# A change to a kernel

A Trainium2 kernel in raw Bass. Each change is traced through the code before it is run; then its result is given, and at the end why.

## The inputs

From the reference program:

~~~python
kernel_name = 'mk_xattn_ffn_d2_seqx_r8_496b78'
~~~

The reference program's inputs, by name, type and shape:

~~~text
x: float32 [64, 64, 256]
ctx_2048: float32 [64, 64, 256]
mask_BxS2_ik0: int32 [64, 64]
L0_xattn_W_q: float32 [64, 512]
L0_xattn_W_kv: float32 [64, 1024]
L0_xattn_W_out: float32 [512, 64]
L0_xattn_b_out: float32 [64]
L0_ffn_gate_w: float32 [16, 256]
L0_ffn_w1: float32 [16, 64, 256]
L0_ffn_w2: float32 [16, 256, 64]
L0_ffn_w3: float32 [16, 64, 256]
L0_ffn_ws_gate: float32 [256, 256]
L0_ffn_ws_up: float32 [256, 256]
L0_ffn_ws_down: float32 [256, 256]
L0_ffn_shared_gate_w: float32 [1, 256]
L1_xattn_Wq: float32 [256, 256]
L1_xattn_bq: float32 [256]
L1_xattn_Wk: float32 [256, 256]
L1_xattn_bk: float32 [256]
L1_xattn_Wv: float32 [256, 256]
L1_xattn_bv: float32 [256]
L1_xattn_Wo: float32 [256, 256]
L1_xattn_bo: float32 [256]
L1_xattn_ln_gamma: float32 [256]
L1_xattn_ln_beta: float32 [256]
L1_xattn_residual_scale: float32 []
L1_ffn_gate_w: float32 [32, 256]
L1_ffn_gate_b: float32 [32]
L1_ffn_w_gate: float32 [32, 256, 128]
L1_ffn_b_gate: float32 [32, 128]
L1_ffn_w_up: float32 [32, 256, 128]
L1_ffn_b_up: float32 [32, 128]
L1_ffn_w_down: float32 [32, 128, 256]
L1_ffn_b_down: float32 [32, 256]
~~~

## The kernel

This version passes the check below. Parts that the changes do not touch are left out, as marked.

~~~python
import concourse.bass as bass
from concourse import mybir
from contextlib import ExitStack
F32 = mybir.dt.float32
BF16 = mybir.dt.bfloat16
I32 = mybir.dt.int32
ALU = mybir.AluOpType
ACT = mybir.ActivationFunctionType
AX = mybir.AxisListType
P = 128
B, S, H = 64, 64, 256
T = B * S
NT = T // P
KT = H // P
EPS = 1e-5
A_HEADS = 8
# ... lines 17 to 38 stand in the diff
    def __call__(self, name, shape, dt=F32):
        words = 1
        for n in shape[1:]:
            words *= n
        first = self.used
        self.used += words
        view = self.whole[0:shape[0], first:first + words]
        if dt != F32:
            view = view.bitcast(dt)
        if len(shape) == 2:
            return view
        dims = dict(zip("abcdef", shape[1:]))
        return view.rearrange(f"p ({' '.join(dims)}) -> p {' '.join(dims)}", **dims)
class Stages:
    def __init__(self, ctx, nc, name, words):
        self.ctx, self.nc = ctx, nc
        self.semaphores = []
        ctx.callback(self.clear)
        self.arena = ctx.enter_context(nc.sbuf_tensor(f"{name}_arena", [P, words], F32))
        self.banks = ctx.enter_context(nc.psum_tensor(f"{name}_banks", [P, 8, 512], F32))
    def clear(self):
        self.nc.clear_and_free_semaphores(self.semaphores)
        self.nc.all_engine_barrier()
    def retire(self, count):
        self.nc.clear_and_free_semaphores(self.semaphores[:count])
        del self.semaphores[:count]
class Stage:
    def __init__(self, stages, name, arena=None):
        self.stages, self.nc, self.name = stages, stages.nc, name
        self.arena = stages.arena if arena is None else arena
        self.used = [0]
    def part(self, name):
        part = Stage(self.stages, name, self.arena)
        part.used = self.used
        return part
    def sbuf(self, name, shape, dt=F32):
        if dt != F32:
            return self.stages.ctx.enter_context(self.nc.sbuf_tensor(f"{self.name}_{name}", shape, dt))
        words = 1
        for n in shape[1:]:
            words *= n
        first = self.used[0]
        self.used[0] += words
        view = self.arena[0:shape[0], first:first + words]
        if len(shape) == 2:
            return view
        dims = dict(zip("abcdef", shape[1:]))
        return view.rearrange(f"p ({' '.join(dims)}) -> p {' '.join(dims)}", **dims)
    def bank(self, first, count=1):
        return self.stages.banks[:, first, :] if count == 1 else self.stages.banks[:, first:first + count, :]
    def sem(self, name):
# ... lines 90 to 139 stand in the diff
    ph = Stage(stages, "attn0")
    ph.used[0] = first
    x_sb, a_dup, b_dup, ctx_d, ident = sb["x"], sb["a_dup"], sb["b_dup"], sb["ctx_d"], sb["ident"]
    xn = ph.sbuf("xn", [P, 2, A_N])
    total = ph.sbuf("row_sum", [P, 1])
# ... lines 145 to 160 left out
    loaded = [ph.sem("tile_loaded0"), ph.sem("tile_loaded1")]
# ... lines 162 to 172 left out
    def done(eng, s, it, per, index):
        if isinstance(it, int):
            if it * per + index >= 0:
                eng.wait_ge(s, it * per + index + 1)
        else:
            eng.wait_ge(s, it * per + (index + 1))
# ... lines 179 to 184 left out
    def tile_loaded(eng, it, t):
        eng.wait_ge(loaded[t % 2], 32 * (t // 2 + 1))
    def rows_loaded(eng, t):
        eng.wait_ge(x_loaded[t % 3], 16 * (t // 3 + 1))
# ... lines 189 to 194 left out
    def _(sp):
        def load(it, t):
            tile = it * 2 + t
            for c in range(2):
                sp.dma_start(ctx_d[c * S:(c + 1) * S, t % 2, :, :],
                             ins["ctx"][bass.ds(tile * 2, 2), :, :].rearrange("b s n -> s b n"))\
                  .then_inc(loaded[t % 2], 16)
        def load_rows(t):
            sp.dma_start(x_sb[:, bass.ds(t, 1), :].rearrange("p a n -> p (a n)"),
# ... lines 204 to 212 stand in the diff
            step_done(sp, s_made, 0, 2 * TILE * t + 2 * TILE - 1)
            load(0, t + 2)
            if t + 3 < NT:
                load_rows(t + 3)
    @block.tensor
    def _(pe):
        def queries_values(it, p):
            t, c = p // TILE, p % TILE
            kt, part = c % KT, c // KT
# ... lines 222 to 233 stand in the diff
                                        b_dup[half, part * A_N:(part + 1) * A_N], start=True, stop=True)
            last.then_inc(qv_made, 1)
        def scores(it, n):
            p, b = n // 2, n % 2
            pair_done(pe, q_ready, it, p)
            step_done(pe, exp_ready, it, n - 2)
            for qt in range(2):
                for h in range(2):
                    half = slice(h * S, (h + 1) * S)
                    last = nc.tensor.matmul(ps_s[:, b, 2 * h + qt, :], q_sb[half, p % 2, b, qt * P:(qt + 1) * P],
                                            ctx_d[half, p // TILE % 2, b, :], start=True, stop=True)
            last.then_inc(s_made, 1)
        def transposes(it, n):
# ... lines 247 to 252 stand in the diff
                        half = slice(d * S, (d + 1) * S)
                        last = nc.tensor.transpose(ps_t[:, d, kt, c * S:(c + 1) * S],
                                                   prob[half, n % 4, c, kt * P:(kt + 1) * P], ident[half, half])
            last.then_inc(t_made, 1)
        def outputs(it, p):
# ... lines 258 to 262 left out
            for h in range(2):
                head = p % TILE * 2 + h
                for kt in range(KT):
                    for b in range(2):
                        last = nc.tensor.matmul(ps_qo[b * S:(b + 1) * S, 0, 0:A_N],
                                                vb[:, p // TILE % 2, kt, b, head * S:(head + 1) * S],
                                                prob_t[:, p % 2, b, kt, 2 * h:2 * h + 2, :],
                                                start=(h == 0 and kt == 0), stop=(h == 1 and kt == KT - 1))
            last.then_inc(o_made, 1)
        def period(it, r):
            if exists(it, r + 1):
# ... lines 274 to 279 stand in the diff
                transposes(it, 2 * r)
            if exists(it, r - 1):
                outputs(it, r - 1)
            if exists(it, r):
# ... lines 284 to 286 left out
    def _(act):
# ... lines 288 to 291 left out
        def copy_values(it, v):
            t, c = v // TILE, v % TILE
            kt, part = c % KT, c // KT
# ... lines 295 to 310 left out
        def norm_apply(it, t):
# ... lines 312 to 314 left out
            nc.scalar.activation(xn[:, t % 2, :], tile, ACT.Identity, bias=shift[:, 0:1], scale=rstd[:, 0:1])\
                .then_inc(xn_ready, 1)
        def exps(it, n):
            step_done(act, max_ready, it, n)
            step_done(act, t_made, it, n - 4)
            step_done(act, rsum_ready, it, n - 2)
            for c in range(4):
# ... lines 322 to 327 stand in the diff
                copy_values(it, r + 2)
            if r % TILE == 1 and exists(it, r + TILE - 1):
                norm_apply(it, r // TILE + 1)
            for b in range(2):
# ... lines 332 to 340 left out
    def _(dve):
# ... lines 342 to 349 left out
        def copy_transposed(it, n):
            step_done(dve, t_made, it, n)
            pair_done(dve, o_made, it, n // 2 - 2)
            nc.vector.tensor_copy(prob_t[:, n // 2 % 2, n % 2, :, :, :].rearrange("p k c (d s) -> p d (k c) s", d=2),
                                  ps_t[:, :, :, :].rearrange("p d k (c s) -> p d (k c) s", s=S)).then_inc(t_ready, 1)
        def residual(it, p):
            tile = x_sb[:, bass.ds(it * 2 + p // TILE, 1), :].rearrange("p a n -> p (a n)")
# ... lines 357 to 362 stand in the diff
                nc.vector.tensor_tensor(tile, ps_qo[:, 0, 0:A_N], tile, ALU.add).then_inc(x_ready, 1)
        def period(it, r):
            if exists(it, r + 1):
                maxima(it, 2 * r + 2)
# ... lines 367 to 370 left out
                reciprocals(it, 2 * r + 2)
            if exists(it, r - 1) and r < TOTAL:
                residual(it, r - 1)
            if exists(it, r):
# ... lines 375 to 380 stand in the diff
    def _(pool):
        def normalise(it, n):
            step_done(pool, rsum_ready, it, n)
            nc.gpsimd.tensor_tensor(prob[:, n % 4, :, :], prob[:, n % 4, :, :],
                                    rsum[:, n % 2, :].unsqueeze(2).to_broadcast([P, 4, A_N]),
                                    ALU.mult).then_inc(prob_ready, 1)
        def mean(it, t):
            tile_done(pool, total_ready, it, t)
            tile_done(pool, shift_ready, it, t - 1)
            nc.gpsimd.tensor_tensor(negmean[:, :], total[:, :], over_n[:, 0:1], ALU.mult).then_inc(mean_ready, 1)
        def inverse_deviation(it, t):
            tile_done(pool, squares_ready, it, t)
            tile_done(pool, rstd_ready, it, t - 1)
# ... lines 394 to 399 stand in the diff
            tile_done(pool, rstd_ready, it, t)
            nc.gpsimd.tensor_tensor(shift[:, :], negmean[:, :], rstd[:, :], ALU.mult).then_inc(shift_ready, 1)
# ... lines 402 to 407 stand in the diff
                mean(it, r // TILE + 2)
            if r % TILE == 0 and exists(it, r + TILE):
                inverse_deviation(it, r // TILE + 1)
                mean_shift(it, r // TILE + 1)
# ... lines 412 to 414 left out
    def finished(eng):
        pair_done(eng, x_ready, 0, TOTAL - 1)
    return ending[0], finished
# ... lines 418 to 423 left out
class Moe:
    def __init__(self, nc, name, experts, top, inner):
        self.name, self.E, self.K, self.I = name, experts, top, inner
        self.CAP = T + P
        self.NB = (T * top + experts * (P - 1)) // P + 1
        self.NB += -self.NB % 8
        self.spare = self.NB - T * top // P
        assert self.spare * P <= self.CAP
        rows = experts * self.CAP + self.spare * P
        self.rows_in = nc.dram_tensor(name + "_rows_in", (rows, RW), F32, kind="Internal").ap()
        self.by_token = nc.dram_tensor(name + "_by_token", (DUMP + P, H), F32, kind="Internal").ap()
    def tables(self, ctx, nc, views=None):
        def sbt(name, shape, dt):
            if views is not None and dt != BF16:
                return views(name, shape, dt)
            return ctx.enter_context(nc.sbuf_tensor(self.name + name, shape, dt))
        E, K = self.E, self.K
        self.place = sbt("_place", [P, NG, K, GT], I32)
        self.weight = sbt("_weight", [P, NG, K, GT], F32)
        self.chosen = sbt("_chosen", [P, NT, K], F32)
        self.iota = sbt("_iota", [P, GT * K, E], F32)
        self.region = sbt("_region", [P, GT, E], F32)
        self.total = sbt("_total", [P, E], BF16)
        self.block_expert = sbt("_block_expert", [1, self.NB], I32)
        self.block_row = sbt("_block_row", [1, self.NB], I32)
        self.pad_row = sbt("_pad_row", [1, E], I32)
def zero_operands(ph, block, nc, sb, w_down0, inner):
    zeroed = ph.sem("operands_zeroed")
    @block.vector
    def _(dve):
# ... lines 454 to 467 stand in the diff
        nc.gpsimd.memset(sb["zeros"][:, :], 0.0).then_inc(made, 1)
        nc.gpsimd.iota(sb["block_iota"][:, :], pattern=[[1, 256]], base=0, channel_multiplier=0,
                       allow_small_or_imprecise_dtypes=True).then_inc(made, 1)
        pool.wait_ge(made, 5)
        nc.gpsimd.affine_select(out=sb["before"][:, :], in_=sb["before"][:, :], compare_op=ALU.is_gt, fill=0.0,
                                base=0, pattern=[[1, P]], channel_multiplier=-1).then_inc(made, 1)
        nc.gpsimd.affine_select(out=sb["upto"][:, :], in_=sb["upto"][:, :], compare_op=ALU.is_ge, fill=0.0,
                                base=0, pattern=[[1, P]], channel_multiplier=-1).then_inc(made, 1)
        for m in moes:
            nc.gpsimd.iota(m.iota[:, :, :], pattern=[[0, GT * m.K], [1, m.E]], base=0, channel_multiplier=0,
                           allow_small_or_imprecise_dtypes=True).then_inc(made, 1)
            nc.gpsimd.iota(m.region[:, :, :], pattern=[[0, GT], [m.CAP, m.E]], base=0, channel_multiplier=0,
                           allow_small_or_imprecise_dtypes=True).then_inc(made, 1)
            nc.gpsimd.iota(m.place[:, :, :, :], pattern=[[GT * P * m.K, NG], [1, m.K], [P * m.K, GT]], base=0,
                           channel_multiplier=m.K).then_inc(made, 1)
# ... lines 483 to 496 stand in the diff
class Tables:
    def __init__(self, ph, m, bias):
        E, NB = m.E, m.NB
        self.bias = bias
        self.first = ph.sbuf("first_blocks", [E, NB])
        self.of_block = ph.sbuf("expert_of_block", [E, NB])
        self.bias_made = ph.sem("block_bias_made")
        self.count = ph.sbuf("count", [E, 4])
        self.count_i = ph.sbuf("count_i", [E, 1], I32)
        self.blocks = ph.sbuf("blocks", [E, 1])
        self.below = ph.sbuf("below", [E, NB])
        self.row = ph.sbuf("row", [1, 3, NB])
        self.pe_done = ph.sem("tables_products")
        self.dve_done = ph.sem("tables_steps")
        self.tables_ready = ph.sem("tables_ready")
        self.padded = [ph.sem("padding_written0"), ph.sem("padding_written1")]
class Entered:
    def __init__(self, m, tb, later_written, later_count):
        self.m, self.tb, self.later_written, self.later_count = m, tb, later_written, later_count
    def tables(self, eng):
        eng.wait_ge(self.tb.dve_done, 9 if self.tb.bias is None else 12)
    def __call__(self, pool):
        self.tables(pool)
        if self.tb.bias is not None:
            pool.wait_ge(self.tb.bias_made, 2)
        for padding_written in self.tb.padded:
            pool.wait_ge(padding_written, 16 * (self.m.E // 2))
        pool.wait_ge(self.later_written, self.later_count)
def table_products(nc, sb, m, tb, ps):
    E, NB = m.E, m.NB
    def counts(pe):
        nc.tensor.matmul(ps[0][0:E, 0:1], m.total[:, :], sb["ones"][:, 0:1], start=True, stop=True)
        nc.tensor.matmul(ps[1][0:1, 0:E], sb["ones"][:, 0:1], m.total[:, :], start=True, stop=True).then_inc(tb.pe_done, 1)
    def ends(pe):
        pe.wait_ge(tb.dve_done, 4)
        nc.tensor.matmul(ps[2][0:E, 0:1], sb["upto"][0:E, 0:E], tb.blocks[:, :], start=True, stop=True).then_inc(tb.pe_done, 1)
    def blocks_below(pe):
        pe.wait_ge(tb.dve_done, 5)
        nc.tensor.matmul(ps[3][0:1, 0:NB], sb["onesf"][0:E, 0:1], tb.below[:, :], start=True, stop=True)
        nc.tensor.matmul(ps[3][0:1, 256:256 + NB], tb.blocks[:, :], tb.below[:, :], start=True, stop=True).then_inc(tb.pe_done, 1)
    return counts, ends, blocks_below
def table_steps(nc, sb, m, tb, ps):
    E, NB = m.E, m.NB
    count, count_i, blocks, below, row = tb.count, tb.count_i, tb.blocks, tb.below, tb.row
    pe_done, dve_done, tables_ready = tb.pe_done, tb.dve_done, tb.tables_ready
    def sizes(dve):
        dve.wait_ge(pe_done, 1)
        nc.vector.tensor_scalar(count[:, 0:1], ps[0][0:E, 0:1], float(P - 1), None, ALU.add).then_inc(dve_done, 1)
        nc.vector.tensor_tensor(m.pad_row[:, :], ps[1][0:1, 0:E], m.region[0:1, 0, :], ALU.add).then_inc(tables_ready, 1)
# ... lines 546 to 551 left out
    def blocks_before(dve):
        dve.wait_ge(pe_done, 2)
        nc.vector.tensor_copy(count[:, 1:2], ps[2][0:E, 0:1]).then_inc(tables_ready, 1)
        dve.wait_ge(tables_ready, 2)
        nc.vector.tensor_scalar(below[:, :], sb["block_iota"][0:E, 0:NB], count[:, 1:2], None, ALU.is_ge).then_inc(dve_done, 1)
    def rows(dve):
        dve.wait_ge(pe_done, 3)
        nc.vector.tensor_scalar(m.block_expert[:, :], ps[3][0:1, 0:NB], float(E - 1), None, ALU.min).then_inc(dve_done, 1)
        nc.vector.tensor_scalar(row[:, 0, :], ps[3][0:1, 0:NB], float(m.CAP), None, ALU.mult).then_inc(dve_done, 1)
        nc.vector.tensor_tensor(row[:, 1, :], sb["block_iota"][0:1, 0:NB], ps[3][0:1, 256:256 + NB], ALU.subtract).then_inc(dve_done, 1)
# ... lines 562 to 577 left out
    def _(act):
        pad(act, mybir.EngineType.Activation, 1)
    @block.sync
    def _(sp):
        pad(sp, mybir.EngineType.SP, 0)
        for s in tb.padded:
            sp.wait_ge(s, 16 * (E // 2))
def block_tables(block, nc, sb, m, tb, ps, counts_final):
    E, NB = m.E, m.NB
# ... lines 587 to 591 left out
    def _(pe):
        counts_final(pe)
        counts(pe)
        ends(pe)
        blocks_below(pe)
        if tb.bias is not None:
            pe.wait_ge(dve_done, 12)
            for u in range(2):
                last = nc.tensor.matmul(ps[0][0:m.I, u * 256:u * 256 + NB], tb.bias[:, u, :], tb.of_block[:, :], start=True, stop=True)
            last.then_inc(tb.bias_made, 1)
    @block.vector
    def _(dve):
        sizes(dve)
        blocks_before(dve)
        rows(dve)
        if tb.bias is not None:
            nc.vector.tensor_tensor(count[:, 2:3], count[:, 1:2], blocks[:, :], ALU.subtract).then_inc(dve_done, 1)
            dve.wait_ge(dve_done, 10)
            nc.vector.tensor_scalar(tb.first[:, :], sb["block_iota"][0:E, 0:NB], count[:, 2:3], None, ALU.is_ge).then_inc(dve_done, 1)
            dve.wait_ge(dve_done, 11)
            nc.vector.tensor_tensor(tb.of_block[:, :], tb.first[:, :], below[:, :], ALU.subtract).then_inc(dve_done, 1)
            dve.wait_ge(tb.bias_made, 1)
            nc.vector.tensor_copy(m.block_bias[:, :, :], ps[0][0:m.I, :].rearrange("p (u n) -> p u n", u=2)[:, :, 0:NB])\
                .then_inc(tb.bias_made, 1)
            dve.wait_ge(tb.bias_made, 2)
    table_pads(block, nc, sb, m, tb)
ALPHA, LIMIT = 1.702, 7.0
def experts(stages, block, nc, sb, m, w_gu, w_down, bias, entered):
    NB, I = m.NB, m.I
    HALVES = P // I
    BODY, RING, OUTS, TAILS = 6, 4, 8, 16
    ph = Stage(stages, f"{m.name}_experts")
# ... lines 624 to 626 left out
    gate = ph.sbuf("gate", [P, 2, 2 // HALVES, P])
# ... lines 628 to 655 left out
    def half(b):
# ... lines 657 to 659 left out
    def block_experts(engine_type):
        loaded = {}
        def of_pair(it, r):
            first = r // 2 * 2
# ... lines 664 to 670 left out
    def _(sp):
        top = m.E * m.CAP + (m.spare - 1) * P
        entered.tables(sp)
        def load(r):
            _, at = nc.values_load_multi_w_load_instructions(
                m.block_row[0:1, 2 * r:2 * r + 2], (mybir.EngineType.SP,), min_val=0,
                max_val=top, skip_runtime_bounds_check_because="block_tables makes rows of whole blocks")
            if r == 0:
                sp.wait_ge(opened, 1)
            if r >= BODY:
                sp.wait_ge(tails_kept, r - BODY + 1)
            for b in range(2):
                sp.dma_start(rows[:, r % BODY, b, :], m.rows_in[bass.ds(at[b], P), :]).then_inc(rows_loaded[r % BODY], 16)
        for r in range(NP):
            load(r)
# ... lines 686 to 804 left out
    def _(pool):
        for s in dict.fromkeys((x_made, x_ready, w_ready, gu_made, gate_ready, gu_used, function_ready, a_ready, y_made, y_ready)):
            pool.sem_inc(s, LD)
        entered(pool)
        pool.sem_inc(opened, 1)
        def store(it, r):
            done(pool, y_ready, it, r)
            pool.sem_inc(passed, 1)
            for b in range(2):
                place = dest[:, r % TAILS, b:b + 1].bitcast(I32)
                pool.indirect_dma_start(m.by_token, bass.IndirectOffsetOnAxis(ap=place, axis=0),
                                        outs[:, r % OUTS, b, :], None, bounds_check=T * m.K - 1, oob_is_err=False)\
                    .then_inc(rows_stored[r % OUTS], 16)
        for r in range(NP):
            store(0, r)
# ... lines 820 to 823 left out
class Routing:
    def __init__(self, ph, nc, sb, m, wg, bias):
        ph = ph.part(f"{m.name}_routing")
        E, K = m.E, m.K
        self.nc, self.sb, self.m, self.wg, self.bias = nc, sb, m, wg, bias
# ... lines 829 to 834 left out
        self.mask = ph.sbuf("mask", [P, GT, E], BF16)
# ... lines 836 to 840 left out
        self.ps = ph.bank(7)
# ... lines 842 to 848 left out
        self.steps = ph.sem("routing_steps")
# ... lines 850 to 868 left out
    def choose(self, dve, it, q, done):
        nc, m, K, E = self.nc, self.m, self.m.K, self.m.E
        done(dve, self.logits_made, it, q)
        ps = self.ps[:, 0:GT * self.W].rearrange("p (j e) -> p j e", j=GT)
# ... lines 873 to 921 left out
        nc, sb, m, E = self.nc, self.sb, self.m, self.m.E
# ... lines 923 to 925 left out
            nc.tensor.matmul(out, sb["before"][:, :], self.mask[:, j, :], start=True, stop=False)
# ... lines 927 to 980 left out
def shared_expert(stages, block, nc, sb, m, w, last_residual, finished, retired, later, later_written, written_before):
    ph = Stage(stages, "shared")
    DEPTH = 4
# ... lines 984 to 1018 left out
    def _(sp):
        sp.wait_ge(opened, 1)
        sp.wait_ge(later_written, written_before)
        for into, source in later:
            sp.dma_start(into, source).then_inc(later_written, 16)
# ... lines 1024 to 1194 left out
def norm_statistics(nc, dve, x_sb, it, q, stats, mv, vare, norm_steps, passed):
    base = it * 6 + 3 * q
    for j in range(GT):
        last = nc.vector.bn_stats(stats[:, j, :], x_sb[:, bass.ds((it * 2 + q) * GT + j, 1), :].rearrange("p a n -> p (a n)"))
# ... lines 1199 to 1202 left out
        last = nc.vector.bn_aggr(mv[:, j, :], stats[:, j, :])
# ... lines 1204 to 1209 left out
    nc.gpsimd.tensor_tensor(rstd[:, :], vare[:, :], sb["minus_half"][:, 0:1].to_broadcast([P, GT]), ALU.pow)\
# ... lines 1211 to 1215 left out
        last = nc.vector.tensor_scalar(xn[:, j, 0:H],
                                       x_sb[:, bass.ds((it * 2 + q) * GT + j, 1), :].rearrange("p a n -> p (a n)"),
                                       mv[:, j, 0:1], rstd[:, j:j + 1], ALU.subtract, ALU.mult)
    last.then_inc(xn_ready, 1)
C_HEADS = 16
C_DH = H // C_HEADS
C_HALF = C_HEADS // KT
VW = C_DH + 1
def attention1(stages, block, nc, ins, sb, before, before_stored, retired, m, w, region, later, later_written, written_before):
    ph = Stage(stages, "attn1")
    x_sb, ident = sb["x"], sb["ident"]
# ... lines 1227 to 1235 left out
    first = ph.used[0]
# ... lines 1237 to 1262 left out
    loaded = [ph.sem("ct_loaded0"), ph.sem("ct_loaded1")]
# ... lines 1264 to 1281 left out
    BODY = 2 * GT
# ... lines 1283 to 1437 left out
    def _(act):
# ... lines 1439 to 1458 left out
        def copy_values(it, r, u):
            use_done(act, bank_made, it, u)
            tdone(act, pv_made, it, r - 4)
            for b in range(2):
                half = slice(b * S, (b + 1) * S)
# ... lines 1464 to 1523 left out
    def _(dve):
# ... lines 1525 to 1547 left out
        def normalise(it, r):
            tdone(dve, pv_made, it, r)
            ps = ps_pv[:, 0:C_HALF * 2 * VW].rearrange("p (h b v) -> p h b v", h=C_HALF, b=2)
# ... lines 1551 to 1557 left out
        def delta_statistics(it, r):
            base = it * (3 * BODY) + 3 * r
# ... lines 1560 to 1569 left out
            nc.vector.tensor_scalar(vare_d[:, r % 2:r % 2 + 1], mv_d[:, r % 2, 1:2], w["rs"][:, 1:2], EPS,
                                    ALU.mult, ALU.add).then_inc(steps_d, 1)
# ... lines 1572 to 1624 left out
    def _(pool):
# ... lines 1626 to 1652 left out
            nc.gpsimd.tensor_tensor(rstd_d[:, r % 2:r % 2 + 1], vare_d[:, r % 2:r % 2 + 1], sb["minus_half"][:, :],
                                    ALU.pow).then_inc(rstd_d_ready, 1)
# ... lines 1655 to 1677 left out
        for r in range(FIRST + len(rounds)):
            step(0, r)
            for t in range((r + 3) * GT, min((r + 4) * GT, NT)):
                add_parts(t)
            if (r + 4) * GT == NT:
                pool.wait_ge(added_by_pool, NT - BY_DVE)
                rt.clear_tails(pool, xf)
        for q in range(NG - Routing.RING, NG):
            rt.mark_sent(pool, 0, q)
    def counts_final(pe):
        gdone(pe, rt.slots_ready, NG // 2 - 1, 1)
        gdone(pe, xft_ready, NG // 2 - 1, 1)
# ... lines 1690 to 1717 stand in the diff
        nc.vector.tensor_scalar(w["rs"][:, 0:1], rs[:, :], 0.0, 0.3, ALU.max, ALU.min).then_inc(steps, 1)
        nc.vector.tensor_copy(sb["masks"][:, :, 0], mask_i[:, :]).then_inc(masked, 1)
        dve.wait_ge(masked, 1)
        nc.vector.tensor_scalar(sb["masks"][:, :, 0], sb["masks"][:, :, 0], 0.5, None, ALU.is_gt).then_inc(masked, 1)
        dve.wait_ge(steps, 3)
        nc.vector.tensor_tensor(w["rs"][:, 1:2], w["rs"][:, 0:1], w["rs"][:, 0:1], ALU.mult).then_inc(steps, 1)
        nc.vector.tensor_scalar(w["gamma"][:, :], w["gamma"][:, :], w["rs"][:, 0:1], None, ALU.mult).then_inc(steps, 1)
        dve.wait_ge(masked, 2)
        nc.vector.tensor_scalar(sb["masks"][:, :, 1], sb["masks"][:, :, 0], 50.0, -50.0, ALU.mult, ALU.add)\
            .then_inc(masked, 1)
        dve.wait_ge(steps, 5)
# ... lines 1729 to 1746 stand in the diff
                                base=0, pattern=[[-C_DH, C_HALF]], channel_multiplier=1).then_inc(made, 1)
        pool.wait_ge(made, 2)
        nc.gpsimd.affine_select(out=head_mask[:, :], in_=head_mask[:, :], compare_op=ALU.is_gt, fill=0.0,
                                base=C_DH, pattern=[[C_DH, C_HALF]], channel_multiplier=-1).then_inc(made, 1)
        pool.wait_ge(made, 3)
        nc.gpsimd.tensor_tensor(w["strip_mask"][:, :], head_mask[:, 0:4], head_mask[:, 4:8], ALU.add).then_inc(made, 1)
        pool.wait_ge(made, 4)
def combine1(stages, block, nc, sb, m, out, region, all_stored):
    K, E, DEPTH = m.K, m.E, 8
    ph = Stage(stages, "combine1", region)
# ... lines 1757 to 1768 left out
    loaded = [ph.sem(f"rows_loaded{n}") for n in range(DEPTH)]
    paired, used = ph.sem("pairs_summed"), ph.sem("sums_used")
    stored = ph.sem("tiles_stored")
    @block.sync
    def _(sp):
        all_stored(sp)
        for t in range(NT):
            if t >= DEPTH:
                sp.wait_ge(paired, t - DEPTH + 1)
            sp.dma_start(got[:, t % DEPTH, :, :], m.by_token[t * P * K:(t + 1) * P * K, :].rearrange("(p k) h -> p k h", k=K))\
              .then_inc(loaded[t % DEPTH], 16)
    @block.tensor
    def _(pe):
# ... lines 1782 to 1787 left out
                last = nc.tensor.transpose(ps_t[0:E, j, :], by_expert[:, g % 2, j, :], sb["ident"][:, :])
            last.then_inc(we_t_made, 1)
        def sum_tile(t):
            pe.wait_ge(paired, t + 1)
            pe.wait_ge(we_t_ready, t // GT + 1)
            if t >= BANKS:
                pe.wait_ge(used, t - BANKS + 1)
            for c in range(2):
                nc.tensor.matmul(ps_sum[:, t % BANKS, 0:H], sb["ident"][:, :], pairs[:, t % RING, c, :],
                                 start=(c == 0), stop=False)
# ... lines 1798 to 1805 left out
    def _(act):
        act.wait_ge(cleared, 1)
        for g in range(NG):
            act.wait_ge(we_t_made, g + 1)
            if g > 1:
                act.wait_ge(summed, GT * (g - 1))
            nc.scalar.activation(by_expert_t[0:E, g % 2, :, :], ps_t[0:E, :, :], ACT.Copy).then_inc(we_t_ready, 1)
    @block.vector
    def _(dve):
        def expert_weights(g):
# ... lines 1816 to 1819 left out
            nc.vector.tensor_tensor(weighted[:, :, :, :], onehot[:, :, :, :],
                                    m.weight[:, g, :, :].rearrange("p k j -> p j k").unsqueeze(3)
                                    .to_broadcast([P, GT, K, E]), ALU.mult).then_inc(expert_steps, 1)
# ... lines 1823 to 1827 left out
        def add_pairs(t):
            dve.wait_ge(loaded[t % DEPTH], 16 * (t // DEPTH + 1))
# ... lines 1830 to 1833 left out
        def add_sum(t):
            dve.wait_ge(summed, t + 1)
            nc.vector.tensor_tensor(sb["x"][:, t, :], ps_sum[:, t % BANKS, 0:H], sb["x"][:, t, :], ALU.add).then_inc(used, 1)
# ... lines 1837 to 1846 left out
        dve.wait_ge(used, NT)
    @block.gpsimd
    def _(pool):
        for t in range(NT):
            pool.wait_ge(used, t + 1)
            pool.dma_start(out[t * P:(t + 1) * P, :], sb["x"][:, t, :]).then_inc(stored, 16)
        pool.wait_ge(stored, 16 * NT)
def build_program(nc, ins, out):
    with ExitStack() as ctx:
        def sbt(name, shape, dt=F32):
            return ctx.enter_context(nc.sbuf_tensor(name, shape, dt))
        m0 = Moe(nc, "l0", experts=16, top=2, inner=64)
        m1 = Moe(nc, "l1", experts=32, top=4, inner=128)
        sb = dict(x=sbt("x_sb", [P, NT, H]), ident=sbt("ident", [P, P]), minus_half=sbt("minus_half", [P, 1]),
                  onesf=sbt("onesf", [P, 1]), ones=sbt("ones", [P, P], BF16), before=sbt("before", [P, P], BF16),
                  upto=sbt("upto", [P, P]), zeros=sbt("zeros", [P, RW]), block_iota=sbt("block_iota", [P, 256]),
                  masks=sbt("masks", [P, NT, 2]), bias1=sbt("bias1", [m1.E, 2, m1.I]), b_down=sbt("b_down_sb", [P, H]),
                  b_out=sbt("b_out", [P, 1]))
        m1.tables(ctx, nc)
        m1.block_bias = sbt("l1_block_bias", [m1.I, 2, m1.NB])
        w1 = dict(gate=sbt("w1_gate", [P, KT, m1.E]), gate_b=sbt("w1_gate_b", [P, m1.E]),
# ... lines 1868 to 1871 left out
        w_down1 = sbt("w_down1", [P, m1.E, H])
        later_loaded = ctx.enter_context(nc.semaphore("later_loaded"))
        weights = sbt("weights", [P, m1.E * KT * 2 * m1.I])
        w_gu1 = weights[:, :].rearrange("p (e k n) -> p e k n", e=m1.E, k=KT)
        first = Views(weights)
        w_gu0 = first("w_gu0", [P, m0.E, KT, 2 * m0.I])
        w_down0 = first("w_down0", [P, 2, m0.E, H])
        w0 = dict(gate=first("w0_gate", [P, KT, m0.E + 1]), shared_in=first("w0_shared_in", [P, 2, KT, H]),
                  shared_out=first("w0_shared_out", [P, 2, H]))
        m0.tables(ctx, nc, first)
        assert first.used <= m1.E * KT * 2 * m1.I
        later = [(w0["gate"][:, :, :], ins["w0_gate"]), (w0["shared_in"][:, :, :, :], ins["shared_in"]),
                 (w0["shared_out"][:, :, :], ins["shared_out"]), (w_gu0[:, :, :, :], ins["w_gu0"]),
                 (w_down0[0:m0.I, 0, :, :], ins["w_down0"]), (w_down0[m0.I:P, 1, :, :], ins["w_down0"])]
        stages = Stages(ctx, nc, "layers", 13950)
        kept = Views(stages.arena)
# ... lines 1888 to 1909 stand in the diff
            first_stored = experts(stages, block, nc, sb, m0, w_gu0, w_down0, None, entered)
            entered = attention1(stages, block, nc, ins, sb, m0, first_stored, retired, m1, w1, w_gu1, pieces, later_loaded, written + 16)
            all_stored = experts(stages, block, nc, sb, m1, w_gu1, w_down1, m1.block_bias, entered)
            combine1(stages, block, nc, sb, m1, out, weights, all_stored)
# ... lines 1914 to 1945 left out
def kernel(**inputs):
# ... lines 1947 to 1950 left out
    arrays, ins = {}, {}
    for name, a in _layouts({n: np.asarray(a) for n, a in inputs.items()}).items():
        arrays["in_" + name] = np.ascontiguousarray(a)
        ins[name] = nc.dram_tensor("in_" + name, a.shape, mybir.dt.from_np(a.dtype), kind="ExternalInput").ap()
# ... lines 1955 to 1958 left out
~~~

## The check

Each version is built for the chip and then run in the instruction-level simulator with its race detector on. The run must end, and the outputs must be finite and agree with the reference within bounds. A version can fail by a data race, a semaphore race, a deadlock, NaN or inf, wrong values, a read of memory that it has not written, or a refusal by the build. The simulator fills memory that was never written with NaN and refuses most reads of bytes that still belong to an earlier tile.

## Change 1, to the kernel above

~~~diff
--- before.py
+++ after.py
@@ -17,22 +17,6 @@
 A_DH = 64
 A_N = H
 LEAD = 2
-class Phase:
-    def __init__(self, ctx, nc, name, views, banks):
-        self.ctx, self.nc, self.name = ctx, nc, name
-        self.views, self.banks = views, banks
-        self.semaphores = []
-        ctx.callback(self.clear)
-    def clear(self):
-        if self.semaphores:
-            self.nc.clear_and_free_semaphores(self.semaphores)
-            self.nc.all_engine_barrier()
-    def sbuf(self, name, shape, dt=F32):
-        return self.views(name, shape, dt)
-    def sem(self, name):
-        semaphore = self.nc.alloc_semaphore(f"{self.name}_{name}")
-        self.semaphores.append(semaphore)
-        return semaphore
 class Views:
     def __init__(self, whole):
         self.whole, self.used = whole, 0
@@ -90,50 +74,59 @@
         semaphore = self.nc.alloc_semaphore(f"{self.name}_{name}")
         self.stages.semaphores.append(semaphore)
         return semaphore
-def setup_attention_weights(ph, block, nc, ins, sb):
-    wq = ph.sbuf("wq_dup", [A_DH, A_HEADS, 2, S])
-    wk = ph.sbuf("wk_h", [A_DH, A_HEADS, S])
-    wv = ph.sbuf("wv_dup", [A_DH, A_HEADS, 2, S])
-    wo = ph.sbuf("wo_h", [A_DH, A_HEADS, S])
-    ps = ph.banks
-    weights_in = ph.sem("weights_in")
-    zeroed = ph.sem("zeroed")
-    folded = ph.sem("products")
-    copied = ph.sem("copied")
+class Fold:
+    def __init__(self, ph):
+        self.wq = ph.sbuf("wq_dup", [A_DH, A_HEADS, 2, S])
+        self.wk = ph.sbuf("wk_h", [A_DH, A_HEADS, S])
+        self.wv = ph.sbuf("wv_dup", [A_DH, A_HEADS, 2, S])
+        self.wo = ph.sbuf("wo_h", [A_DH, A_HEADS, S])
+        self.ps = ph.bank(0, 2)
+        self.queries_in, self.values_in = ph.sem("query_weights_in"), ph.sem("value_weights_in")
+        self.b_out_in = ph.sem("b_out_in")
+        self.ident_made = ph.sem("ident_made")
+        self.folded = ph.sem("products")
+        self.copied = ph.sem("copied")
+def setup_attention_weights(fold, block, nc, ins, sb):
+    wq, wk, wv, wo, ps = fold.wq, fold.wk, fold.wv, fold.wo, fold.ps
     @block.sync
     def _(sp):
+        sp.dma_start(wk[:, :, :], ins["wk"]).then_inc(fold.queries_in, 16)
         for c in range(2):
-            sp.dma_start(wq[:, :, c, :], ins["wq"]).then_inc(weights_in, 16)
-            sp.dma_start(wv[:, :, c, :], ins["wv"]).then_inc(weights_in, 16)
-            sp.dma_start(sb["b_out"][c * S:(c + 1) * S, :], ins["b_out"]).then_inc(weights_in, 16)
-        sp.dma_start(wk[:, :, :], ins["wk"]).then_inc(weights_in, 16)
-        sp.dma_start(wo[:, :, :], ins["wo"]).then_inc(weights_in, 16)
+            sp.dma_start(wq[:, :, c, :], ins["wq"]).then_inc(fold.queries_in, 16)
+    @block.scalar
+    def _(act):
+        act.dma_start(wo[:, :, :], ins["wo"]).then_inc(fold.values_in, 16)
+        for c in range(2):
+            act.dma_start(wv[:, :, c, :], ins["wv"]).then_inc(fold.values_in, 16)
     @block.gpsimd
     def _(pool):
-        pool.memset(sb["minus_half"][:, :], -0.5)
-        pool.memset(sb["onesf"][:, :], 1.0)
-        pool.memset(sb["ident"][:, :], 0.0).then_inc(zeroed, 1)
-        pool.wait_ge(zeroed, 1)
+        pool.memset(sb["minus_half"][:, :], -0.5).then_inc(fold.ident_made, 1)
+        pool.memset(sb["onesf"][:, :], 1.0).then_inc(fold.ident_made, 1)
+        pool.memset(sb["ident"][:, :], 0.0).then_inc(fold.ident_made, 1)
+        pool.wait_ge(fold.ident_made, 3)
         pool.affine_select(out=sb["ident"][:, :], in_=sb["ident"][:, :], compare_op=ALU.not_equal, fill=1.0,
-                           base=0, pattern=[[-1, P]], channel_multiplier=1).then_inc(zeroed, 1)
+                           base=0, pattern=[[-1, P]], channel_multiplier=1).then_inc(fold.ident_made, 1)
     @block.tensor
     def _(pe):
-        pe.wait_ge(weights_in, 16 * 8)
+        pe.wait_ge(fold.queries_in, 48)
         for h in range(A_HEADS):
-            nc.tensor.matmul(ps[:, 0, h * S:(h + 1) * S], wq[:, h, :, :].rearrange("d c s -> d (c s)"),
-                             wk[:, h, :], start=True, stop=True)
+            last = nc.tensor.matmul(ps[:, 0, h * S:(h + 1) * S],
+                                    wq[:, h, :, :].rearrange("d c s -> d (c s)"),
+                                    wk[:, h, :], start=True, stop=True)
+        last.then_inc(fold.folded, 1)
+        pe.wait_ge(fold.values_in, 48)
         for h in range(A_HEADS):
-            last = nc.tensor.matmul(ps[:, 1, h * S:(h + 1) * S], wv[:, h, :, :].rearrange("d c s -> d (c s)"),
+            last = nc.tensor.matmul(ps[:, 1, h * S:(h + 1) * S],
+                                    wv[:, h, :, :].rearrange("d c s -> d (c s)"),
                                     wo[:, h, :], start=True, stop=True)
-        last.then_inc(folded, 1)
+        last.then_inc(fold.folded, 1)
     @block.vector
     def _(dve):
-        dve.wait_ge(folded, 1)
-        nc.vector.tensor_scalar(sb["a_dup"][:, :], ps[:, 0, :], float(A_DH) ** -0.5, None, ALU.mult).then_inc(copied, 1)
-        nc.vector.tensor_copy(sb["b_dup"][:, :], ps[:, 1, :]).then_inc(copied, 1)
-        dve.wait_ge(copied, 2)
-        dve.wait_ge(weights_in, 16 * 8)
-def attention0(stages, block, first, nc, ins, sb, scratch, later=(), later_written=None):
+        dve.wait_ge(fold.folded, 1)
+        nc.vector.tensor_scalar(sb["a_dup"][:, :], ps[:, 0, :], float(A_DH) ** -0.5, None, ALU.mult).then_inc(fold.copied, 1)
+        dve.wait_ge(fold.folded, 2)
+        nc.vector.tensor_copy(sb["b_dup"][:, :], ps[:, 1, :]).then_inc(fold.copied, 1)
+def attention0(stages, block, first, nc, ins, sb, scratch, fold, setup1, constants, later=(), later_written=None):
     TILE = 4
     TOTAL = NT * TILE
     BODY = 2 * TILE
@@ -204,9 +197,13 @@
                          ins["x"][bass.ds(t * P, P), :]).then_inc(x_loaded[t % 3], 16)
         load_rows(0)
         load(0, 0)
+        for half in range(2):
+            sp.dma_start(sb["b_out"][half * S:(half + 1) * S, :], ins["b_out"]).then_inc(fold.b_out_in, 16)
         load_rows(1)
         load(0, 1)
         load_rows(2)
+        constants.loads(sp)
+        constants.tables_made(sp)
         for into, source in later:
             sp.dma_start(into, source).then_inc(later_written, 16)
         for t in range(NT - 2):
@@ -222,12 +219,16 @@
             if c == 0:
                 tile_done(pe, xn_ready, it, t)
                 tile_loaded(pe, it, t)
+            if p == 0:
+                pe.wait_ge(fold.copied, 1)
             pair_done(pe, v_ready, it, p - 1)
             pair_done(pe, x_ready, it, p - 4)
             for b in range(2):
                 half = slice(b * S, (b + 1) * S)
                 nc.tensor.matmul(ps_qo[:, b, A_N:2 * A_N], a_dup[half, c * P:(c + 1) * P],
                                  xn[half, t % 2, :], start=True, stop=True)
+            if p == 0:
+                pe.wait_ge(fold.copied, 2)
             for b in range(2):
                 half = slice(b * S, (b + 1) * S)
                 last = nc.tensor.matmul(ps_qo[:, b, 0:A_N], ctx_d[half, t % 2, b, kt * P:(kt + 1) * P],
@@ -247,6 +248,9 @@
             step_done(pe, prob_ready, it, n)
             step_done(pe, t_ready, it, n - 1)
             pe.sem_inc(passed, 1)
+            if n == 0:
+                pe.wait_ge(fold.ident_made, 4)
+                setup1.bias_used(pe)
             for c in range(4):
                 for kt in range(KT):
                     for d in range(2):
@@ -274,6 +278,8 @@
                 scores(it, 2 * r + 2)
             if exists(it, r + 2):
                 queries_values(it, r + 2)
+            if r == -2:
+                setup1.bias_product(pe)
             if exists(it, r + 1):
                 scores(it, 2 * r + 3)
             if exists(it, r):
@@ -322,6 +328,7 @@
                 last = nc.scalar.activation(prob[:, n % 4, c, :], ps_s[:, n % 2, c, :], ACT.Exp,
                                             bias=negmax[:, n % 2, c:c + 1], accum_out=sums[:, n % 2, c:c + 1])
             last.then_inc(exp_ready, 1)
+        setup1.loads(act)
         def period(it, r):
             if exists(it, r + 2):
                 copy_queries(it, r + 2)
@@ -357,6 +364,7 @@
             pair_done(dve, o_made, it, p)
             pair_done(dve, x_ready, it, p - 1)
             if p % TILE == TILE - 1:
+                dve.wait_ge(fold.b_out_in, 32)
                 nc.vector.scalar_tensor_tensor(out=tile, in0=ps_qo[:, 0, 0:A_N], scalar=sb["b_out"][:, 0:1], in1=tile,
                                                op0=ALU.add, op1=ALU.add).then_inc(x_ready, 1)
             else:
@@ -375,6 +383,8 @@
                 copy_transposed(it, 2 * r + 1)
             if exists(it, r + 1):
                 reciprocals(it, 2 * r + 3)
+        setup1.steps_of(dve)
+        constants.bias(dve)
         run(dve, period)
         ending.append(lambda: residual(0, TOTAL - 1))
     @block.gpsimd
@@ -394,6 +404,7 @@
             nc.gpsimd.tensor_scalar(vare[:, :], squares[:, :], 1.0 / A_N, EPS, ALU.mult, ALU.add).then_inc(vare_ready, 1)
             tile_done(pool, vare_ready, it, t)
             tile_done(pool, xn_ready, it, t - 1)
+            pool.wait_ge(fold.ident_made, 4)
             nc.gpsimd.tensor_tensor(rstd[:, :], vare[:, :], sb["minus_half"][:, :], ALU.pow)\
                 .then_inc(rstd_ready, 1)
         def mean_shift(it, t):
@@ -402,6 +413,9 @@
         nc.gpsimd.memset(over_n[:, :], -1.0 / A_N).then_inc(over_n_set, 1)
         pool.wait_ge(over_n_set, 1)
         def period(it, r):
+            if r == -1:
+                setup1.masks_of(pool)
+                constants.tables(pool)
             if exists(it, r + 1):
                 normalise(it, 2 * r + 2)
             if r % TILE == 3 and exists(it, r + TILE + 1):
@@ -454,14 +468,14 @@
         nc.vector.memset(sb["b_down"][:, :], 0.0).then_inc(zeroed, 1)
         nc.vector.memset(w_down0[inner:P, 0, :, :], 0.0).then_inc(zeroed, 1)
         nc.vector.memset(w_down0[0:inner, 1, :, :], 0.0).then_inc(zeroed, 1)
-        dve.wait_ge(zeroed, 3)
     return zeroed
-def setup_constants(ph, block, nc, ins, sb, moes, zeroed):
-    m0, m1 = moes
-    made = ph.sem("constants_made")
-    bias_in, bias_raised = ph.sem("bias_loaded"), ph.sem("bias_raised")
-    @block.gpsimd
-    def _(pool):
+class Constants:
+    def __init__(self, ph, nc, ins, sb, moes, zeroed):
+        self.nc, self.ins, self.sb, self.moes, self.zeroed = nc, ins, sb, moes, zeroed
+        self.made = ph.sem("constants_made")
+        self.bias_in, self.bias_raised = ph.sem("bias_loaded"), ph.sem("bias_raised")
+    def tables(self, pool):
+        nc, sb, moes, made = self.nc, self.sb, self.moes, self.made
         nc.gpsimd.memset(sb["ones"][:, :], 1.0).then_inc(made, 1)
         nc.gpsimd.memset(sb["before"][:, :], 1.0).then_inc(made, 1)
         nc.gpsimd.memset(sb["upto"][:, :], 1.0).then_inc(made, 1)
@@ -483,14 +497,14 @@
             nc.gpsimd.memset(m.total[:, :], 0.0).then_inc(made, 1)
         nc.gpsimd.iota(sb["zeros"][:, DEST:DEST + 1].bitcast(I32), pattern=[[0, 1]], base=DUMP,
                        channel_multiplier=1).then_inc(made, 1)
-        pool.wait_ge(made, 8 + 4 * len(moes))
-    @block.vector
-    def _(dve):
+    def tables_made(self, eng):
+        eng.wait_ge(self.made, 8 + 4 * len(self.moes))
+    def bias(self, dve):
+        nc, sb, bias_in, bias_raised = self.nc, self.sb, self.bias_in, self.bias_raised
         dve.wait_ge(bias_in, 32)
         nc.vector.tensor_scalar(sb["bias1"][:, 1, :], sb["bias1"][:, 1, :], 1.0, None, ALU.add).then_inc(bias_raised, 1)
-        dve.wait_ge(bias_raised, 1)
-    @block.sync
-    def _(sp):
+    def loads(self, sp):
+        ins, sb, m1, bias_in, zeroed = self.ins, self.sb, self.moes[1], self.bias_in, self.zeroed
         sp.dma_start(sb["bias1"][:, :, :], ins["bias_gu1"].rearrange("e (u n) -> e u n", u=2)).then_inc(bias_in, 16)
         sp.wait_ge(zeroed, 1)
         sp.dma_start(sb["b_down"][0:m1.E, :], ins["b_down1"]).then_inc(bias_in, 16)
@@ -1690,28 +1704,31 @@
         tdone(pe, clip_ready, NG // 2 - 1, BODY - 1)
     block_tables(block, nc, sb, m, tb, [ps_x[:, 0, :], ps_x[:, 1, :], ps_s[:, 0, :], ps_s[:, 1, :]], counts_final)
     return Entered(m, tb, later_written, written_before + 16 * len(later))
-def setup_attention1(ph, block, nc, ins, sb, w):
-    mask_i = ph.sbuf("mask_i", [P, NT], I32)
-    rs = ph.sbuf("rs_in", [P, 1])
-    bv = ph.sbuf("bv_in", [P, KT])
-    bv_wide = ph.sbuf("bv_wide", [P, KT, P])
-    ps_b = ph.banks[:, 0, :]
-    bias_made = ph.sem("bias_made")
-    loaded, steps, masked = ph.sem("weights_loaded"), ph.sem("scale_steps"), ph.sem("mask_steps")
-    names = ("q", "k", "v", "o", "gate")
-    @block.sync
-    def _(sp):
-        for n in names:
-            sp.dma_start(w[n][:, :, :], ins["w_" + n]).then_inc(loaded, 16)
+class SetupAttention1:
+    def __init__(self, ph, nc, ins, sb, w):
+        self.nc, self.ins, self.sb, self.w = nc, ins, sb, w
+        self.mask_i = ph.sbuf("mask_i", [P, NT], I32)
+        self.rs = ph.sbuf("rs_in", [P, 1])
+        self.bv = ph.sbuf("bv_in", [P, KT])
+        self.bv_wide = ph.sbuf("bv_wide", [P, KT, P])
+        self.ps_b = ph.bank(5)
+        self.bias_made = ph.sem("bias_made")
+        self.loaded, self.steps, self.masked = ph.sem("weights_loaded"), ph.sem("scale_steps"), ph.sem("mask_steps")
+        self.made = ph.sem("head_mask_made")
+    def loads(self, act):
+        ins, sb, w, loaded = self.ins, self.sb, self.w, self.loaded
+        for n in ("q", "k", "v", "o", "gate"):
+            act.dma_start(w[n][:, :, :], ins["w_" + n]).then_inc(loaded, 16)
         for n in ("bq", "bk"):
-            sp.dma_start(w[n][:, :], ins[n]).then_inc(loaded, 16)
-        sp.dma_start(bv[:, :], ins["bv"]).then_inc(loaded, 16)
+            act.dma_start(w[n][:, :], ins[n]).then_inc(loaded, 16)
+        act.dma_start(self.bv[:, :], ins["bv"]).then_inc(loaded, 16)
         for n in ("bo", "beta", "gamma", "gate_b"):
-            sp.dma_start(w[n][:, :], ins[n].broadcast_to([P, w[n].shape[1]])).then_inc(loaded, 16)
-        sp.dma_start(rs[:, :], ins["rs"].broadcast_to([P, 1])).then_inc(loaded, 16)
-        sp.dma_start(mask_i[:, :], ins["mask"]).then_inc(loaded, 16)
-    @block.vector
-    def _(dve):
+            act.dma_start(w[n][:, :], ins[n].broadcast_to([P, w[n].shape[1]])).then_inc(loaded, 16)
+        act.dma_start(self.rs[:, :], ins["rs"].broadcast_to([P, 1])).then_inc(loaded, 16)
+        act.dma_start(self.mask_i[:, :], ins["mask"]).then_inc(loaded, 16)
+    def steps_of(self, dve):
+        nc, sb, w, loaded, steps, masked = self.nc, self.sb, self.w, self.loaded, self.steps, self.masked
+        bv, bv_wide, rs, mask_i, ps_b, bias_made = self.bv, self.bv_wide, self.rs, self.mask_i, self.ps_b, self.bias_made
         dve.wait_ge(loaded, 16 * 14)
         nc.vector.tensor_copy(bv_wide[:, :, :], bv[:, :].unsqueeze(2).to_broadcast([P, KT, P])).then_inc(steps, 1)
         nc.vector.tensor_scalar(w["bq"][:, :], w["bq"][:, :], C_DH ** -0.5, None, ALU.mult).then_inc(steps, 1)
@@ -1729,18 +1746,19 @@
         dve.wait_ge(masked, 3)
         dve.wait_ge(bias_made, 1)
         nc.vector.tensor_tensor(w["bo"][:, :], ps_b[:, 0:H], w["bo"][:, :], ALU.add).then_inc(steps, 1)
-        dve.wait_ge(steps, 6)
-    @block.tensor
-    def _(pe):
+    def bias_product(self, pe):
+        nc, w, loaded, steps, ps_b, bv_wide, bias_made = (self.nc, self.w, self.loaded, self.steps, self.ps_b, self.bv_wide,
+                                                          self.bias_made)
         pe.wait_ge(loaded, 16 * 14)
         pe.wait_ge(steps, 1)
         for kt in range(KT):
             last = nc.tensor.matmul(ps_b[:, 0:H], bv_wide[:, kt, :], w["o"][:, kt, :], start=(kt == 0), stop=(kt == KT - 1))
         last.then_inc(bias_made, 1)
-    @block.gpsimd
-    def _(pool):
+    def bias_used(self, pe):
+        pe.wait_ge(self.steps, 6)
+    def masks_of(self, pool):
+        nc, w, made = self.nc, self.w, self.made
         head_mask = w["head_mask"]
-        made = ph.sem("head_mask_made")
         nc.gpsimd.memset(head_mask[:, :], 1.0).then_inc(made, 1)
         pool.wait_ge(made, 1)
         nc.gpsimd.affine_select(out=head_mask[:, :], in_=head_mask[:, :], compare_op=ALU.is_ge, fill=0.0,
@@ -1888,22 +1906,21 @@
         kept.used = 5600
         sb.update(a_dup=kept("a_dup", [P, A_HEADS * S]), b_dup=kept("b_dup", [P, A_HEADS * S]),
                   ctx_d=kept("ctx_d", [P, 2, 2, A_N]))
-        with ExitStack() as setup:
-            temporary = Views(stages.arena)
-            phases = [Phase(setup, nc, name, temporary, stages.banks[:, 2 * n:2 * n + 2, :])
-                      for n, name in enumerate(("fold", "setup1", "constants"))]
-            block = setup.enter_context(nc.Block())
-            zeroed = zero_operands(phases[0], block, nc, sb, w_down0, m0.I)
-            setup_attention_weights(phases[0], block, nc, ins, sb)
-            setup_attention1(phases[1], block, nc, ins, sb, w1)
-            setup_constants(phases[2], block, nc, ins, sb, (m0, m1), zeroed)
         later += [(m.rows_in[m.E * m.CAP:m.E * m.CAP + m.spare * P, :].rearrange("(c p) h -> p c h", p=P),
                    sb["zeros"][:, :].unsqueeze(1).to_broadcast([P, m.spare, RW])) for m in (m0, m1)]
         written = 16 * len(later)
         part = 2
         pieces = [(w_gu1[:, c:c + part, :, :], ins["w_gu1"][:, c:c + part, :, :]) for c in range(0, m1.E, part)]
         with nc.Block() as block:
-            last_residual, finished = attention0(stages, block, kept.used, nc, ins, sb, w_down1, later, later_loaded)
+            temporary = Stage(stages, "setup")
+            fold = Fold(temporary.part("fold"))
+            setup1 = SetupAttention1(temporary.part("setup1"), nc, ins, sb, w1)
+            zeroed = zero_operands(temporary, block, nc, sb, w_down0, m0.I)
+            constants = Constants(temporary.part("constants"), nc, ins, sb, (m0, m1), zeroed)
+            assert temporary.used[0] <= 5600
+            setup_attention_weights(fold, block, nc, ins, sb)
+            last_residual, finished = attention0(stages, block, kept.used, nc, ins, sb, w_down1, fold, setup1, constants, later,
+                                                 later_loaded)
             attention_semaphores = len(stages.semaphores)
             entered = shared_expert(stages, block, nc, sb, m0, w0, last_residual, finished, attention_semaphores, ((w_down1[:, :, :], ins["w_down1"]),), later_loaded, written)
             retired = len(stages.semaphores)
~~~

### Trace

1. Hunks in order.
- `Phase` is deleted, and with it its semaphore clear and its barrier.
- `Fold` holds wq, wk, wv, wo, banks 0-1 and six semaphores. `b_out` moves to attention0, and wo and wv move to the scalar queue.
- attention0's sync body gains the `b_out` loads, `constants.loads` and `constants.tables_made`.
- The tensor body gains `fold.copied` waits at p == 0, `ident_made` and `bias_used` at n == 0, and `bias_product` at r == -2.
- The scalar body gains `setup1.loads`.
- The vector body gains a `b_out_in` wait in the residual, then `steps_of` and `bias` before `run`.
- The pool body gains an `ident_made` wait, then `masks_of` and `tables` at r == -1.
- `zero_operands` loses its last wait. `Constants` and `SetupAttention1` become classes, with ps_b at bank 5.
- `build_program` drops the setup block and builds everything in the main block.

2. Arena. `kept.used = 5600`, then a_dup 512, b_dup 512 and ctx_d 1024 words give 7648, where attention0 starts (`ph.used[0] = first`). Temporaries: wq 1024, wk 512, wv 1024, wo 512, rs 1, bv 2, bv_wide 256, together 3331 words. They lie under 5600 and do not overlap attention0. `mask_i` is I32, so `Stage.sbuf` gives it a separate tensor of 128 bytes per partition. The growth is small and the full SBUF total cannot be formed from the printed lines.

3. Do the fold counts match? queries_in: wk once and wq twice, 48. values_in: wo once and wv twice, 48. b_out_in: two loads, 32. ident_made: three memsets, then affine_select after `wait_ge(..., 3)`, total 4. copied: 2. folded: 1, then 2. Each equals its wait. The Trainium skill has a DMA's full 16 as the sign that its data landed, and here each total needs every DMA of its group.

4. First use of a_dup and b_dup. The vector engine writes a_dup after folded 1 and b_dup after folded 2. queries_values(0) waits copied 1 before `a_dup[half, ...]` and copied 2 before `b_dup[half, ...]`. Later pairs follow on the same tensor queue. The order holds.

5. PSUM banks 0-1. Who writes them next? The bank numbers of ps_qo, ps_s and ps_t stand in omitted lines. The shapes give ps_qo two banks, ps_s four and ps_t two. If ps_s holds banks 0-3, scores(0) is their next writer; it waits on q_ready for pair 0, which follows queries_values(0) and therefore copied 2, so both reads are over. If ps_qo were banks 0-1, the b = 1 query product could write bank 1 before the b_dup copy, since only copied 1 has been awaited. The printed lines do not show that placement, so no fault follows from it.

6. Bank 5. `bias_product` writes it at r == -2 and the vector engine adds it to bo at steps 6. `bias_used` waits steps 6 immediately before transposes(0), whose target is ps_t, which fits ps_t covering bank 5. scores(1) at r == -1 has no such wait, so ps_s must not include bank 5; that assignment is also omitted. With ps_s at 0-3, ps_t at 4-5 and ps_qo at 6-7, both placements are guarded.

7. Does the vector engine's early wait deadlock? steps_of waits 16 * 14. Loads on the scalar queue: five weights, bq and bk, bv, four broadcasts, rs and mask make 14. It then waits bias_made, which needs the tensor engine past queries_values(0), hence xn_ready for tile 0. norm_apply is on scalar, and mean, inverse_deviation and mean_shift on pool; the printed vector functions produce no normalisation input, though parts are omitted. Copied 1 and 2 come earlier on the vector queue. bias_product needs steps 1, made before the vector wait. No cycle appears.

8. Steps count: bv_wide 1, bq 2, rs 3, square 4, gamma 5, bo 6. masked: copy 1, is_gt 2, affine 3. The in-engine waits remain. steps 6 stands in for the removed final wait, on the tensor queue.

9. Sync queue. After x and ctx tiles 0 and 1 and row tile 2, it issues bias1, waits zeroed 1 (the b_down memset, at the head of the vector queue), issues b_down, then waits 16 on made. Pool increments: 5 + 2 + 8 + 1 = 16. Pool reaches r == -1 after work that uses only tile 0's statistics, already loaded; mean(1) follows the tables. The vector `bias` waits bias_in 32, issued before tables_made, so those two do not wait on each other. `later` reads zeros only after made is 16, which covers the DUMP iota.

10. Removed wait `zeroed, 3`. The two w_down0 memsets cover partitions inner:P of slot 0 and 0:inner of slot 1; the DMAs in `later` cover the complements, so there is no overlap. Readers come in experts, after many vector-engine increments that follow those memsets in its strict FIFO, the order the Trainium skill gives that queue.

11. ident and minus_half. transposes(0) waits ident_made 4; the pow in inverse_deviation waits ident_made 4 on the pool queue, which raised it earlier. No self-lock, since affine_select was issued before it. ones, before, upto and the moe tables are finished ahead of normalise(0), whose prob_ready every later tensor step follows.

12. Semaphore lifetime. About 15 setup semaphores join `stages.semaphores` ahead of attention0's, and `attention_semaphores = len(stages.semaphores)` is taken after it, so they retire with that group. bias_raised is raised once and never awaited; the raise precedes attention0's vector work. The live total cannot be formed here; the code that calls retire is omitted.

13. Arena reuse by shared_expert. Its words may begin at 0. The temporaries' last readers are the fold matmuls, the bias product and the steps_of reads, all finished before transposes(0); the shared bodies follow attention0 on each queue and its sync loads wait `opened`. Stale overlap is not found.

14. Weighing: no certain fault was found. The riskiest new access is the bank 5 bias product beside attention0's banks; `pe.wait_ge(self.steps, 6)` before transposes(0) closes it if ps_t owns the bank, and `pe.wait_ge(fold.copied, 2)` closes banks 0-1 under the matching layout. A bank conflict from an unseen layout would be the next likeliest outcome. The forecast is a pass.

Verdict before the run: it passes the check (chance of passing: 75 in 100).

### Result

The version passed the check. It also gave the right result on a Trainium2 chip.

## Why change 1 passed

A near version failed with a data race:

~~~text
RaceCondition: Single-core race (core 0)
WRITE(zeros) without proper synchronization with prior op READ(zeros) that updates later_loaded to 112, but this WRITE only waited on later_loaded >= 0. The prior op is SDMA packets on HWDGE queue of SP (qSPDynamicHW) engines 0,1,2,3,4,5,6,7,8,9,10,11,12,13,14,15 (#20 on engine 0).
Prior Instruction I-120 :  SP DMACopy out=[dt.float32@l0_rows_in_set+18382848:[[272, 128], [34816, 16], [1, 272]]] in=[dt.float32@zeros_set:[[272, 128], [0, 16], [1, 272]]] queue=qSPDynamicHW mode=Copy oob_is_err=True cce_op=AluOpType.bypass single_packet=False ant_dge_precooked=True  update:S[later_loaded]+=16
[cut]
~~~

From that version to this one:

~~~diff
--- before.py
+++ after.py
@@ -204,4 +204,5 @@
         load_rows(2)
         constants.loads(sp)
+        constants.tables_made(sp)
         for into, source in later:
             sp.dma_start(into, source).then_inc(later_written, 16)
@@ -497,5 +498,6 @@
         nc.gpsimd.iota(sb["zeros"][:, DEST:DEST + 1].bitcast(I32), pattern=[[0, 1]], base=DUMP,
                        channel_multiplier=1).then_inc(made, 1)
-        pool.wait_ge(made, 8 + 4 * len(moes))
+    def tables_made(self, eng):
+        eng.wait_ge(self.made, 8 + 4 * len(self.moes))
     def bias(self, dve):
         nc, sb, bias_in, bias_raised = self.nc, self.sb, self.bias_in, self.bias_raised
~~~

The weak place is `sb["zeros"]`. The change moved its producer, `constants.tables(pool)`, into attention0's pool period at `r == -1`, while sync in the same block issues the `later` DMAs. The last two of these read `zeros` into each `rows_in`. Before the change, the producer sat in a separate setup block ending in `pool.wait_ge(made, 8 + 4 * len(moes))`, and the DMAs came in the next block.

Now `constants.tables_made(sp)` stands directly before the `later` loop. Pool raises `made` by 5 (three memsets, the `zeros` memset, `block_iota`), 2 selects, 4 for each of two moes and 1 for the DEST iota: 16, exactly the awaited value. So both writes of `zeros` must have completed.

The near version lacked that call and kept the wait on pool, which holds pool and not sync. Its message names a READ of `zeros` by I-120 bringing `later_loaded` to 112, the seventh of eight DMAs and the first that reads `zeros`, against a WRITE that waited on nothing of it. The message is cut before the writer; likely it is the `zeros` memset or the DEST iota on pool. The deciding rule comes from the code and the message: sync's read and pool's writes need a semaphore that sync itself waits on.

The trace in hindsight. The forecast was right. Step 9 decided it: it recounted 5 + 2 + 8 + 1 = 16 and said the wait covers the DUMP iota that `later` reads. Step 14 then ranked bank 5 as the riskiest access and did not mention `zeros`.

Step 11's "are finished ahead of normalise(0)" is false as stated: a Pool core may start the next instruction while other cores still write the previous one, as the Trainium skill says; the completion behind prob_ready, and sync's `made` wait, carry the order.

Steps 5 and 6 rested on bank placements in left-out lines, step 7 on partly omitted bodies, and steps 12 and 13 on unseen retire and shared_expert code. The pass settles for the simulator that these caused no detected conflict or deadlock.

To carry over. When setup work is folded into a block that runs beside its consumers, check for each buffer that the engine issuing the read, a DMA queue included, waits on the producer's count for that buffer or on a later completion that follows it, as the one behind prob_ready does here; a wait left on the producing engine does not hold the reader.
